# A change to a kernel

A Trainium2 kernel in raw Bass. Each change is traced through the code before it is run; then its result is given, and at the end why.

## The inputs

The reference program's inputs, by name, type and shape:

~~~text
x: float32 [2, 1024, 256]
ctx_1024: float32 [2, 64, 256]
mask_BxSxS2_ik1: int32 [2, 1024, 64]
L0_xattn_Wq: float32 [256, 256]
L0_xattn_bq: float32 [256]
L0_xattn_Wk: float32 [256, 256]
L0_xattn_bk: float32 [256]
L0_xattn_Wv: float32 [256, 256]
L0_xattn_bv: float32 [256]
L0_xattn_Wo: float32 [256, 256]
L0_xattn_bo: float32 [256]
L0_ffn_P_w: float32 [64, 256]
L0_ffn_U1: float32 [12, 64]
L0_ffn_U2: float32 [12, 64]
L0_ffn_U3: float32 [12, 64]
L0_ffn_W1: float32 [12, 256, 256]
L0_ffn_W2: float32 [12, 256, 256]
L0_ffn_b2: float32 [12, 256]
~~~

## The kernel

This version passes the check below. Parts that the changes do not touch are left out, as marked.

~~~python
from contextlib import ExitStack
import concourse.bass as bass
from concourse import mybir
ALU = mybir.AluOpType
ACT = mybir.ActivationFunctionType
AX_X = mybir.AxisListType.X
F32 = mybir.dt.float32
F32R = mybir.dt.float32r
BF16 = mybir.dt.bfloat16
I32 = mybir.dt.int32
U32 = mybir.dt.uint32
P = 128
MASKED = -2.0 ** 99
# ... lines 14 to 16 left out
def xattn_ffn_kernel(nc: bass.Bass, x, mask, ctx_t, wq_t, bq, wk_t, bk, wv_t, bv, wo_t, bo,
                     p_w, u_t, w1_t, w2_t, b2, out):
    BATCH, SEQ, D = x.shape
    KEYS = mask.shape[2]
    HEADS = 16
    DK = D // HEADS
    C = D // P
    TPB = SEQ // P
    T = BATCH * TPB
    EXPERTS = w1_t.shape[1]
    PAIRS = EXPERTS // 2
    ROUTES = 3 * EXPERTS
    HPC = P // DK
    HP = HEADS // 2
    VW = DK + 1
    CHUNKS = 2 * PAIRS
    RING = 3
    SCALE = float(DK) ** -0.5
    assert 2 * KEYS == P and C == 2 and EXPERTS % 2 == 0 and CHUNKS == T - 4
    def later(t, n):
        return not isinstance(t, int) or t >= n
    def slot1(t):
# ... lines 39 to 46 stand in the diff
    with ExitStack() as ctx:
        def sb(name, shape, dt=F32):
            return ctx.enter_context(nc.sbuf_tensor(name, shape, dt))
        def sem(name):
            return ctx.enter_context(nc.semaphore(name))
        x_all = sb("x_all", [P, T, D])
        mask_all = sb("mask_all", [P, T, KEYS], I32)
        ctx_sb = sb("ctx_sb", [P, C, BATCH * KEYS])
        wk_sb = sb("wk_sb", [P, C, D])
        wq_sb = sb("wq_sb", [P, C, D])
        wv_sb = sb("wv_sb", [P, C, D])
        wo_sb = sb("wo_sb", [P, C, D])
        bq_sb = sb("bq_sb", [P, C])
        bk_sb = sb("bk_sb", [P, C])
        bv_sb = sb("bv_sb", [P, D])
# ... lines 62 to 68 stand in the diff
        head_of = sb("head_of", [P, HPC])
        iota_e = sb("iota_e", [P, EXPERTS])
        minus_half = sb("minus_half", [P, 1])
# ... lines 72 to 74 left out
        ident_b = sb("ident_b", [P, P], BF16)
        mask_bias = sb("mask_bias", [P, T, KEYS], BF16)
        ctx_dup = sb("ctx_dup", [P, C, BATCH, 2, KEYS])
        kt = sb("kt", [P, C, BATCH * KEYS])
        kt_h = sb("kt_h", [P, C, BATCH * KEYS])
        kt_l = sb("kt_l", [P, C, BATCH * KEYS])
        kbd_h = sb("kbd_h", [P, C, BATCH, HPC, KEYS], F32R)
        kbd_l = sb("kbd_l", [P, C, BATCH, HPC, KEYS], F32R)
# ... lines 83 to 90 stand in the diff
        mean_var = sb("mean_var", [P, 2])
        var_eps = sb("var_eps", [P, 1])
        rstd = sb("rstd", [P, 1])
        xn = sb("xn", [P, D])
# ... lines 95 to 97 left out
        s_d = sb("s_d", [P, HEADS, KEYS])
        s_max = sb("s_max", [P, HEADS])
        prob = sb("prob", [P, HEADS, KEYS])
        prob_t = sb("prob_t", [P, HP, P])
        r_sum = sb("r_sum", [P, HEADS])
        a_n = sb("a_n", [P, D])
# ... lines 104 to 109 stand in the diff
        top = sb("top", [P, 3, 8])
        top_i = sb("top_i", [P, 3, 8], U32)
        top_d = sb("top_d", [P, 3, TOP_K])
        top_e = sb("top_e", [P, 3 * TOP_K])
        e_sum = sb("e_sum", [P, 3])
        e_rec = sb("e_rec", [P, 3])
        top_w = sb("top_w", [P, 3, TOP_K])
        at_e = sb("at_e", [P, 3, EXPERTS, TOP_K])
# ... lines 118 to 124 stand in the diff
        h = sb("h", [P, D])
        h_h = sb("h_h", [P, C, P], F32R)
        h_l = sb("h_l", [P, C, P], F32R)
        banks = ctx.enter_context(nc.psum_tensor("banks", [P, 8, 512], F32))
        ps_s = banks[:, 0:2, :].rearrange("p b (h k) -> p (b h) k", k=KEYS)
        ps_pt = banks[:, 2:4, :].rearrange("p b n -> p (b n)").rearrange("p (j t) -> p j t", t=P)
        ps_v = banks[:, 4, 0:HP * 2 * VW]
        ps_x = banks[:, 5, 0:D].rearrange("p (c t) -> p c t", c=C)
        ps_a = banks[:, 6, 0:D].rearrange("p (c t) -> p c t", c=C)
        ps_o = banks[:, 6, 0:D]
        ps_q = banks[:, 7, 0:D].rearrange("p (c t) -> p c t", c=C)
# ... lines 136 to 151 stand in the diff
        xb_ready = sem("xb_ready")
        bn_done, stats_ready, xn_ready = sem("bn_done"), sem("stats_ready"), sem("xn_ready")
        xt_done, xt_copied = sem("xt_done"), sem("xt_copied")
        q_done, q_hi, q_ready = sem("q_done"), sem("q_hi"), sem("q_ready")
        s_done, s_maxed, s_ready = sem("s_done"), sem("s_maxed"), sem("s_ready")
        p_ready, pt_done, pt_copied = sem("p_ready"), sem("pt_done"), sem("pt_copied")
        pv_done, sum_rec, a_ready = sem("pv_done"), sem("sum_rec"), sem("a_ready")
        at_done, a_hi, a_lo = sem("at_done"), sem("a_hi"), sem("a_lo")
        o_done, x2_ready = sem("o_done"), sem("x2_ready")
# ... lines 161 to 168 stand in the diff
        acc = sem("acc")
        h_ready, ht_done, h_hi, h_lo = sem("h_ready"), sem("ht_done"), sem("h_hi"), sem("h_lo")
        stored = sem("stored")
        x_dram = x.rearrange("b (p j) d -> b p j d", j=TPB)
        out_dram = out.rearrange("b (p j) d -> p b j d", j=TPB)
        mask_dram = mask.rearrange("b (p j) k -> b p j k", j=TPB)
        rows = lambda w: w.rearrange("(c p) n -> p c n", c=C)
        w_dram = [w.rearrange("(c p) e o -> p c (e o)", c=C) for w in (w1_t, w2_t)]
# ... lines 177 to 198 stand in the diff
                    sp.wait_ge(w_split, n - RING + 1)
                sp.dma_start(stage[:, n % RING, :, :],
                             w_dram[layer][:, :, pair * 2 * D:(pair + 1) * 2 * D]).then_inc(w_in[n % RING], 16)
            def store(b, j, sums):
                sp.wait_ge(acc, sums)
                sp.dma_start(out_dram[:, b, j, :], x_all[:, j + b * TPB, :]).then_inc(stored, 16)
            for b in range(BATCH):
                with sp.Fori(0, TPB if b < BATCH - 1 else TPB - 1) as j:
                    store(b, j, 2 * SUMS * j + (2 * SUMS * b * TPB + 3 * SUMS))
            store(BATCH - 1, TPB - 1, 2 * SUMS * T)
            sp.wait_ge(stored, 16 * T)
        @block.gpsimd
        def _(pool):
            pool.memset(ident[:, :], 0.0).then_inc(consts_set, 1)
            pool.memset(ones[:, :], 1.0).then_inc(consts_set, 1)
            pool.memset(head_of[:, :], 1.0).then_inc(consts_set, 1)
            pool.memset(minus_half[:, :], -0.5).then_inc(consts_set, 1)
            pool.memset(eps[:, :], LN_EPS).then_inc(consts_set, 1)
            pool.memset(euler[:, :], EULER).then_inc(consts_set, 1)
            pool.iota(iota_e[:, :], pattern=[[1, EXPERTS]], base=0, channel_multiplier=0,
                      allow_small_or_imprecise_dtypes=True).then_inc(consts_set, 1)
            pool.wait_ge(consts_set, 7)
            pool.affine_select(out=ident[:, :], in_=ident[:, :], compare_op=ALU.not_equal, fill=1.0, base=0,
                               pattern=[[-1, P]], channel_multiplier=1).then_inc(consts_set, 1)
            pool.affine_select(out=head_of[:, :], in_=head_of[:, :], compare_op=ALU.is_ge, fill=0.0, base=0,
                               pattern=[[-DK, HPC]], channel_multiplier=1).then_inc(consts_set, 1)
# ... lines 225 to 230 stand in the diff
                pool.wait_ge(var, t + 1)
                pool.tensor_tensor(rstd[:, :], var_eps[:, :], minus_half[:, :], ALU.pow).then_inc(out_sem, 1)
            def add_output_bias(t):
                pool.wait_ge(xn_ready, t + 1)
                pool.tensor_tensor(x_all[:, t, :], x_all[:, t, :], bo_sb[:, :], ALU.add).then_inc(xb_ready, 1)
            def split_weights(n, slot):
                pool.wait_ge(w_hi, n + 1)
                pool.tensor_tensor(w_l[:, n, :, :], stage[:, slot, :, :], w_h[:, n, :, :].bitcast(F32),
                                   ALU.subtract).then_inc(w_split, 1)
# ... lines 240 to 249 stand in the diff
                    split_weights(g * RING + r, r)
            for n in range(CHUNKS - RING, CHUNKS):
                if n < CHUNKS - 1:
                    attention(n + 5)
                else:
                    add_output_bias(T - 1)
                    inverse_deviation(0, stats2_ready, var2_ready, rstd2_ready)
                split_weights(n, n % RING)
            def exponentials(t):
# ... lines 259 to 270 stand in the diff
                    act.wait_ge(q_done, t)
                nc.scalar.activation(xn_t[:, :, :], ps_x, ACT.Copy).then_inc(xt_copied, 1)
            def q_high(t):
                act.wait_ge(q_done, t + 1)
                if later(t, 1):
                    act.wait_ge(s_done, t)
                for c in range(C):
                    nc.scalar.activation(q_h[:, c, :], ps_q[:, c, :], ACT.Identity,
                                         bias=bq_sb[:, c:c + 1]).then_inc(q_hi, 1)
            def exp_scores(t):
                act.wait_ge(s_ready, t + 1)
                if later(t, 1):
                    act.wait_ge(pt_done, 2 * t)
                nc.scalar.activation(prob[:, :, :], s_d[:, :, :], ACT.Exp).then_inc(p_ready, 1)
            def copy_pt(t):
                if later(t, 1):
                    act.wait_ge(pv_done, t)
                for half in range(2):
                    act.wait_ge(pt_done, 2 * t + half + 1)
                    j = half * HP // 2
                    nc.scalar.activation(prob_t[:, j:j + HP // 2, :], ps_pt[:, j:j + HP // 2, :],
                                         ACT.Copy).then_inc(pt_copied, 1)
            def a_high(t):
                act.wait_ge(at_done, t + 1)
# ... lines 295 to 310 stand in the diff
            copy_xt(3)
            def attention(t):
                copy_pt(t)
                a_high(t - 1)
                q_high(t + 2)
                exp_scores(t + 1)
            def split_weights(g, r):
                act.wait_ge(w_in[r], g * 16 + 16)
                nc.scalar.activation(w_h[:, g * RING + r, :, :], stage[:, r, :, :], ACT.Copy).then_inc(w_hi, 1)
            attention(1)
            copy_xt(4)
            with act.Fori(0, CHUNKS // RING - 1) as g:
                for r in range(RING):
                    attention(g * RING + (r + 2))
                    split_weights(g, r)
                    copy_xt(g * RING + (r + 5))
            for r in range(RING):
                attention(T - 2 - RING + r)
# ... lines 329 to 342 stand in the diff
            def copy_c3t(t):
                act.wait_ge(c3t_done, t + 1)
                nc.scalar.activation(c3_t[:, :], ps_c3, ACT.Copy).then_inc(c3t_copied, 1)
            def gelu(t, acc_count):
                act.wait_ge(acc, acc_count)
                if later(t, 1):
                    act.wait_ge(ht_done, t)
                nc.scalar.activation(h[:, :], h_in[:, :], ACT.Gelu).then_inc(h_ready, 1)
            gelu(0, SUMS)
            def experts(t):
# ... lines 353 to 359 stand in the diff
            h_high(T - 2)
            copy_c3t(T - 2)
            gelu(T - 1, SUMS * 2 * (T - 1))
# ... lines 363 to 365 left out
        def _(dve):
            def statistics(t, src, done, ready):
                dve.bn_stats(bn[:, :], src[:, t, :]).then_inc(done, 1)
# ... lines 369 to 371 left out
            def normalise(t, src, dst, rstd_sem, ready):
                dve.wait_ge(rstd_sem, t + 1)
                dve.tensor_scalar(dst[:, :], src[:, t, :], mean_var[:, 0:1], rstd[:, 0:1],
                                  ALU.subtract, ALU.mult).then_inc(ready, 1)
            def stats1(t):
                statistics(t, x_all, bn_done, stats_ready)
            def normalise1(t):
                if later(t, 1):
                    dve.wait_ge(xt_done, t)
                normalise(t, x_all, xn, rstd_ready, xn_ready)
# ... lines 382 to 384 left out
            def q_low(t):
# ... lines 386 to 388 left out
                for c in range(C):
                    ins = dve.scalar_tensor_tensor(out=q_l[:, c, :], in0=ps_q[:, c, :], scalar=bq_sb[:, c:c + 1],
                                                   in1=q_h[:, c, :].bitcast(F32), op0=ALU.add, op1=ALU.subtract)
                ins.then_inc(q_ready, 1)
# ... lines 393 to 395 left out
            def subtract_max(t):
# ... lines 397 to 399 left out
                dve.tensor_tensor(s_d[:, :, :], ps_s, s_max[:, :].unsqueeze(2).to_broadcast([P, HEADS, KEYS]),
                                  ALU.subtract).then_inc(s_ready, 1)
            def divide_by_sum(t):
                dve.wait_ge(pv_done, t + 1)
                pv = ps_v.rearrange("p (h v) -> p h v", v=VW)
                dve.reciprocal(r_sum[:, :], pv[:, :, DK]).then_inc(sum_rec, 1)
                dve.wait_ge(sum_rec, t + 1)
                if later(t, 1):
                    dve.wait_ge(at_done, t)
                dve.tensor_tensor(a_n[:, :].rearrange("p (h v) -> p h v", v=DK), pv[:, :, 0:DK],
                                  r_sum[:, :].unsqueeze(2).to_broadcast([P, HEADS, DK]),
                                  ALU.mult).then_inc(a_ready, 1)
            def a_low(t):
                dve.wait_ge(a_hi, t + 1)
                if later(t, 1):
                    dve.wait_ge(o_done, t)
                dve.tensor_tensor(a_l[:, :, :], ps_a, a_h[:, :, :].bitcast(F32), ALU.subtract).then_inc(a_lo, 1)
            def add_attention(t):
                dve.wait_ge(o_done, t + 1)
                dve.wait_ge(xb_ready, t + 1)
                o = ps_o_last if isinstance(t, int) and t == T - 1 else ps_o
                dve.tensor_tensor(x_all[:, t, :], o, x_all[:, t, :], ALU.add).then_inc(x2_ready, 1)
            dve.wait_ge(x_in[0], 16)
# ... lines 423 to 429 stand in the diff
            dve.wait_ge(kt_done, 1)
            for c in range(C):
                dve.tensor_scalar(kt[:, c, :], banks[:, 0, c * P:(c + 1) * P], bk_sb[:, c:c + 1], SCALE,
                                  ALU.add, ALU.mult).then_inc(setup_dve, 1)
            dve.wait_ge(setup_dve, 3)
# ... lines 435 to 458 stand in the diff
                for side in range(2):
                    r = slice(side * KEYS, (side + 1) * KEYS)
                    v = banks[r, 2 + b, 0:D].rearrange("p (j s v) -> p j s v", s=2, v=DK)[:, :, side, :]
# ... lines 462 to 468 stand in the diff
            normalise1(2)
            stats1(3)
            max_scores(1)
# ... lines 472 to 490 stand in the diff
                subtract_max(t + 1)
                a_low(t - 1)
                q_low(t + 2)
                normalise1(t + 3)
                divide_by_sum(t)
# ... lines 496 to 502 stand in the diff
            attention(T - 4)
            def xf_low(t):
                dve.wait_ge(xf_hi, t + 1)
                dve.tensor_tensor(xf_l[:, :, :], ps_t, xf_h[:, :, :].bitcast(F32), ALU.subtract).then_inc(xf_lo, 1)
            def h_low(t):
                dve.wait_ge(h_hi, t + 1)
                dve.tensor_tensor(h_l[:, :, :], ps_t, h_h[:, :, :].bitcast(F32), ALU.subtract).then_inc(h_lo, 1)
            def find_top(t):
                n = ROUTE_STEPS * t
                dve.wait_ge(z_done, t + 1)
                dve.tensor_copy(z_sb[:, :, :].rearrange("p r e -> p (r e)"), ps_z).then_inc(route, 1)
# ... lines 514 to 518 left out
                if later(t, 1):
                    dve.wait_ge(e_ready, t)
                dve.tensor_tensor(top_d[:, :, :], top[:, :, 0:TOP_K],
                                  top[:, :, 0:1].to_broadcast([P, 3, TOP_K]), ALU.subtract).then_inc(route, 1)
                for r in range(3):
                    dve.max_index(top_i[:, r, :], top[:, r, :], z_sb[:, r, :]).then_inc(route, 1)
            def combine_weights(t):
                n = ROUTE_STEPS * t + ROUTE_INDEX
                dve.wait_ge(route, n)
                dve.tensor_tensor(at_e[:, :, :, :],
                                  top_i[:, :, 0:TOP_K].unsqueeze(2).to_broadcast([P, 3, EXPERTS, TOP_K]),
                                  iota_e[:, :].unsqueeze(1).unsqueeze(3).to_broadcast([P, 3, EXPERTS, TOP_K]),
                                  ALU.is_equal).then_inc(route, 1)
# ... lines 532 to 537 left out
                dve.tensor_tensor(top_w[:, :, :], e, e_rec[:, :].unsqueeze(2).to_broadcast([P, 3, TOP_K]),
                                  ALU.mult).then_inc(route, 1)
                dve.wait_ge(route, n + 4)
                dve.tensor_tensor(w_at_e[:, :, :, :], at_e[:, :, :, :],
                                  top_w[:, :, :].unsqueeze(2).to_broadcast([P, 3, EXPERTS, TOP_K]),
                                  ALU.mult).then_inc(route, 1)
                dve.wait_ge(route, n + 5)
                if later(t, 1):
                    dve.wait_ge(c_moved, t)
                dve.tensor_reduce(c_new[:, :, :], w_at_e[:, :, :, :], AX_X, ALU.add).then_inc(route, 1)
            def move_weights(t):
                dve.wait_ge(route, ROUTE_STEPS * (t + 1))
                if later(t, 1):
                    dve.wait_ge(c3t_done, t)
                    dve.wait_ge(acc, SUMS * (2 * t + 1))
                dve.tensor_copy(c_cur[:, :, :], c_new[:, :, :]).then_inc(c_moved, 1)
            def sum_pair(slot, pair, weights, sums, added):
                dve.wait_ge(pair_done, PAIRS * slot + pair + 1)
                for e in (2 * pair, 2 * pair + 1):
                    product = banks[:, BANK[pair], (e % 2) * D:(e % 2 + 1) * D]
                    if pair == 0 and e >= added:
                        dve.tensor_scalar(sums[e % 2][:, :], product, weights[:, e:e + 1], None,
                                          ALU.mult).then_inc(acc, 1)
                        continue
                    if pair > 0:
                        dve.wait_ge(acc, SUMS * slot + e - 1)
                    dve.scalar_tensor_tensor(out=sums[e % 2][:, :], in0=product, scalar=weights[:, e:e + 1],
                                             in1=sums[e % 2][:, :], op0=ALU.mult, op1=ALU.add).then_inc(acc, 1)
# ... lines 566 to 579 stand in the diff
                dve.tensor_tensor(sum2[0][:, :], ps_y, x_all[:, t, :], ALU.add).then_inc(y_added, 1)
                dve.wait_ge(y_added, t + 1)
                dve.wait_ge(c_moved, t + 1)
            def layer2_pairs(t, pairs):
                for pair in pairs:
                    sum_pair(slot2(t), pair, c_cur[:, 1, :], sum2, 1)
                    if pair == PAIRS - 1:
                        last_sum(slot2(t), sum2, x_all[:, t, :])
            max_scores(T - 2)
            subtract_max(T - 2)
            statistics(0, x_all, bn2_done, stats2_ready)
            a_low(T - 4)
            q_low(T - 1)
# ... lines 593 to 602 stand in the diff
            add_attention(T - 3)
            combine_weights(0)
            normalise2(1)
            layer1_pairs(0, range(0, 2))
            a_low(T - 2)
            divide_by_sum(T - 1)
# ... lines 609 to 617 stand in the diff
            def experts(t, ahead=True):
                if ahead:
                    statistics(t + 2, x_all, bn2_done, stats2_ready)
                layer1_pairs(t + 1, range(0, 3))
                if ahead:
                    normalise2(t + 2)
                layer1_pairs(t + 1, range(3, 4))
                h_low(t)
                layer1_pairs(t + 1, range(4, PAIRS))
                start_layer2(t)
                layer2_pairs(t, range(0, 1))
                if ahead:
                    xf_low(t + 2)
# ... lines 631 to 633 left out
                layer2_pairs(t, range(4, PAIRS))
# ... lines 635 to 638 left out
            with dve.Fori(1, T - 2) as t:
# ... lines 640 to 643 left out
            layer2_pairs(T - 1, range(PAIRS))
        @block.tensor
        def _(pe):
            def split_product(dst, left, right):
                (lh, ll), (rh, rl) = left, right
                terms = [(c, a, b) for c in range(C) for a, b in ((lh, rh), (ll, rh), (lh, rl))]
                for i, (c, a, b) in enumerate(terms):
                    ins = pe.matmul(dst, a(c), b(c), start=(i == 0), stop=(i == len(terms) - 1))
                return ins
# ... lines 653 to 659 stand in the diff
                                        ctx_sb[:, c, :], start=(c == 0), stop=(c == C - 1))
                ins.then_inc(kt_done, 1)
            def values_project():
                pe.wait_ge(v_in, 16)
                pe.wait_ge(setup_dve, 1)
                for b in range(BATCH):
                    for c in range(C):
                        ins = pe.matmul(banks[:, 2 + b, 0:D], ctx_dup[:, c, b, :, :].rearrange("p s k -> p (s k)"),
# ... lines 668 to 674 stand in the diff
                ins.then_inc(g_done, 1)
            def transpose_x(t):
                pe.wait_ge(xn_ready, t + 1)
                if later(t, 1):
                    pe.wait_ge(xt_copied, t)
                for c in range(C):
                    ins = pe.transpose(ps_x[:, c, :], xn[:, c * P:(c + 1) * P], ident[:, :])
                ins.then_inc(xt_done, 1)
            def queries(t):
                pe.wait_ge(xt_copied, t + 1)
                if later(t, 1):
                    pe.wait_ge(q_ready, t)
                for m in range(C):
                    for c in range(C):
                        ins = pe.matmul(ps_q[:, m, :], wq_sb[:, c, m * P:(m + 1) * P], xn_t[:, c, :],
                                        start=(c == 0), stop=(c == C - 1))
                ins.then_inc(q_done, 1)
            def scores(t, b):
# ... lines 693 to 695 left out
                for c in range(C):
# ... lines 697 to 702 left out
                    ins = pe.matmul(banks[:, c, :], q_h[:, c, :], kl, start=False, stop=True)
                ins.then_inc(s_done, 1)
            def transpose_probs(t):
# ... lines 706 to 708 left out
                for half in range(2):
                    for j in range(half * HP // 2, (half + 1) * HP // 2):
                        ins = pe.transpose(ps_pt[:, j, :], prob[:, 2 * j:2 * j + 2, :].rearrange("p h k -> p (h k)"),
                                           ident[:, :])
                    ins.then_inc(pt_done, 1)
            def weigh_values(t, b):
                if later(t, 1):
                    pe.wait_ge(a_ready, t)
                for half in range(2):
                    pe.wait_ge(pt_copied, 2 * t + half + 1)
                    for j in range(half * HP // 2, (half + 1) * HP // 2):
                        ins = pe.matmul(ps_v[:, j * 2 * VW:(j + 1) * 2 * VW], prob_t[:, j, :], v_ext[:, b, j, :],
                                        start=True, stop=True)
                ins.then_inc(pv_done, 1)
            def transpose_a(t):
                pe.wait_ge(a_ready, t + 1)
                if later(t, 1):
                    pe.wait_ge(x2_ready, t)
                for c in range(C):
                    ins = pe.transpose(ps_a[:, c, :], a_n[:, c * P:(c + 1) * P], ident[:, :])
                ins.then_inc(at_done, 1)
            def output_project(t):
                pe.wait_ge(a_lo, t + 1)
                o = ps_o_last if isinstance(t, int) and t == T - 1 else ps_o
                split_product(o, (whole(a_h), whole(a_l)), (whole(wo_h), whole(wo_l))).then_inc(o_done, 1)
            def transpose_xf(t):
                pe.wait_ge(xf_ready, t + 1)
                if later(t, 2):
                    pe.wait_ge(h_lo, t - 1)
                else:
                    pe.wait_ge(xf_lo if t else xt_copied, 1 if t else T)
                for c in range(C):
# ... lines 741 to 766 stand in the diff
                        pe.wait_ge(acc, SUMS * slot - SUMS + 2 * pair + 2)
                    n = layer * PAIRS + pair
# ... lines 769 to 788 stand in the diff
            transpose_x(3)
            pe.wait_ge(setup_dve, SETUP)
            def attention(t, b, b_next):
                scores(t + 1, b_next)
                transpose_probs(t)
                transpose_a(t - 1)
# ... lines 795 to 802 stand in the diff
            attention(T - 3, BATCH - 1, BATCH - 1)
            transpose_xf(0)
            scores(T - 1, BATCH - 1)
            transpose_probs(T - 2)
            transpose_a(T - 3)
            logits(0)
            weigh_values(T - 2, BATCH - 1)
            output_project(T - 3)
            pe.wait_ge(w_split, PAIRS)
            pe.wait_ge(s_ready, T)
            expert_pairs(0, range(0, 2), xf_parts, 0)
            transpose_probs(T - 1)
            transpose_a(T - 2)
            weigh_values(T - 1, BATCH - 1)
            output_project(T - 2)
            expert_pairs(0, range(2, 4), xf_parts, 0)
            transpose_a(T - 1)
            expert_pairs(0, range(4, 5), xf_parts, 0)
            pe.wait_ge(a_lo, T)
            expert_pairs(0, range(5, PAIRS), xf_parts, 0)
            transpose_xf(1)
            output_project(T - 1)
            logits(1)
            pe.wait_ge(w_split, CHUNKS)
            def experts(t, ahead=True):
                expert_pairs(slot1(t + 1), range(0, 3), xf_parts, 0)
                transpose_h(t)
                transpose_c3(t)
                expert_pairs(slot1(t + 1), range(3, PAIRS), xf_parts, 0)
                expert_bias(t)
# ... lines 833 to 838 left out
                expert_pairs(slot2(t), range(3, PAIRS), h_parts, 1)
            experts(0)
            with pe.Fori(1, T - 2) as t:
# ... lines 842 to 883 left out
~~~

## The check

Each version is built for the chip and then run in the instruction-level simulator with its race detector on. The run must end, and the outputs must be finite and agree with the reference within bounds. A version can fail by a data race, a semaphore race, a deadlock, NaN or inf, wrong values, a read of memory that it has not written, or a refusal by the build. The simulator fills memory that was never written with NaN and refuses most reads of bytes that still belong to an earlier tile.

## Change 1, to the kernel above

~~~diff
--- before.py
+++ after.py
@@ -39,8 +39,11 @@
         return 0 if isinstance(t, int) and t == 0 else 2 * t - 1
     def slot2(t):
         return 2 * T - 1 if isinstance(t, int) and t == T - 1 else 2 * t + 2
-    KBD = 5 + 2 * C * BATCH
-    SETUP = KBD + 9 + 4 * BATCH
+    KBD = 5 + 2 * C
+    V_SET = KBD + 2 * BATCH
+    SETUP = V_SET + 1
+    FIRST = 2
+    ROW = 32
     SUMS = EXPERTS + 1
     BANK = (0, 1, 2, 3, 4, 6)
     ROUTE_Z, ROUTE_TOP, ROUTE_EXP, ROUTE_INDEX, ROUTE_STEPS = 1, 4, 5, 8, 14
@@ -62,7 +65,7 @@
         bo_sb = sb("bo_sb", [P, D])
         pw_sb = sb("pw_sb", [p_w.shape[0], D])
         u_sb = sb("u_sb", [p_w.shape[0], ROUTES])
-        b2_sb = sb("b2_sb", [EXPERTS, D])
+        b2_sb = sb("b2_sb", [3 * ROW, D])
         stage = sb("stage", [P, RING, C, 2 * D])
         ident = sb("ident", [P, P])
         ones = sb("ones", [P, P])
@@ -83,8 +86,8 @@
         v_ext = sb("v_ext", [P, BATCH, HP, 2 * VW])
         wo_h = sb("wo_h", [P, C, D], F32R)
         wo_l = sb("wo_l", [P, C, D], F32R)
-        g_h = sb("g_h", [P, C, ROUTES], F32R)
-        g_l = sb("g_l", [P, C, ROUTES], F32R)
+        g = sb("g", [P, C, ROUTES])
+        b2_hhl = sb("b2_hhl", [3 * ROW, D], F32R)
         w_h = sb("w_h", [P, CHUNKS, C, 2 * D], F32R)
         w_l = sb("w_l", [P, CHUNKS, C, 2 * D], F32R)
         bn = sb("bn", [P, 6])
@@ -104,6 +107,7 @@
         a_h = sb("a_h", [P, C, P], F32R)
         a_l = sb("a_l", [P, C, P], F32R)
         xf = sb("xf", [P, D])
+        xf_t = sb("xf_t", [P, C, P])
         xf_h = sb("xf_h", [P, C, P], F32R)
         xf_l = sb("xf_l", [P, C, P], F32R)
         z_sb = sb("z_sb", [P, 3, EXPERTS])
@@ -118,7 +122,8 @@
         w_at_e = sb("w_at_e", [P, 3, EXPERTS, TOP_K])
         c_new = sb("c_new", [P, 3, EXPERTS])
         c_cur = sb("c_cur", [P, 3, EXPERTS])
-        c3_t = sb("c3_t", [EXPERTS, P])
+        c3_hlh = sb("c3_hlh", [P, 3, ROW])
+        c3_t = sb("c3_t", [3 * ROW, P], F32R)
         sum1 = [sb(f"sum1_{i}", [P, D]) for i in range(2)]
         sum2 = [sb(f"sum2_{i}", [P, D]) for i in range(2)]
         h_in = sb("h_in", [P, D])
@@ -136,16 +141,20 @@
         ps_o_last = banks[:, 7, P:P + D]
         ps_g = banks[:, 6, 0:C * ROUTES].rearrange("p (c r) -> p c r", c=C)
         ps_t = banks[:, 5, 0:D].rearrange("p (c t) -> p c t", c=C)
-        ps_c3 = banks[0:EXPERTS, 7, 0:P]
+        ps_c3 = banks[0:3 * ROW, 7, 0:P]
         ps_y = banks[:, 7, P:P + D]
         ps_z = banks[:, 7, P + D:P + D + ROUTES]
-        x_in = [sem(f"x_in{b}") for b in range(BATCH)]
-        k_in, q_in, mask_in, v_in, o_in, ffn_in = (sem(n) for n in ("k_in", "q_in", "mask_in", "v_in", "o_in", "ffn_in"))
+        x_in = [sem(f"x_in{i}") for i in range(3)]
+        k_in, q_in, v_in, o_in, ffn_in = (sem(n) for n in ("k_in", "q_in", "v_in", "o_in", "ffn_in"))
+        mask_in = [sem(f"mask_in{b}") for b in range(BATCH)]
+        ctx_in, bq_in = sem("ctx_in"), sem("bq_in")
         w_in = [sem(f"w_in{r}") for r in range(RING)]
         bv_in, bo_in = sem("bv_in"), sem("bo_in")
         consts_set = sem("consts_set")
         setup_dve = sem("setup_dve")
         kt_done, v_done, g_done = sem("kt_done"), sem("v_done"), sem("g_done")
+        ident_b_set, wo_hi, wo_lo = sem("ident_b_set"), sem("wo_hi"), sem("wo_lo")
+        mask_set, kbd1_set, b2_set = sem("mask_set"), sem("kbd1_set"), sem("b2_set")
         w_hi = sem("w_hi")
         w_split = sem("w_split")
         var_ready, rstd_ready = sem("var_ready"), sem("rstd_ready")
@@ -161,8 +170,9 @@
         bn2_done, stats2_ready, xf_ready = sem("bn2_done"), sem("stats2_ready"), sem("xf_ready")
         var2_ready, rstd2_ready = sem("var2_ready"), sem("rstd2_ready")
         xft_done, xf_hi, xf_lo = sem("xft_done"), sem("xf_hi"), sem("xf_lo")
+        xf_copied = sem("xf_copied")
         z_done, route, e_ready = sem("z_done"), sem("route"), sem("e_ready")
-        c_moved = sem("c_moved")
+        c_moved, c3_hi, c3_lo = sem("c_moved"), sem("c3_hi"), sem("c3_lo")
         c3t_done, c3t_copied, y_done = sem("c3t_done"), sem("c3t_copied"), sem("y_done")
         y_added = sem("y_added")
         pair_done = sem("pair_done")
@@ -177,22 +187,19 @@
         block = ctx.enter_context(nc.Block())
         @block.sync
         def _(sp):
-            sp.dma_start(x_all[:, 0:TPB, :], x_dram[0]).then_inc(x_in[0], 16)
-            sp.dma_start(ctx_sb[:, :, :], rows(ctx_t)).then_inc(k_in, 16)
+            sp.dma_start(x_all[:, 0:FIRST, :], x_dram[0][:, 0:FIRST, :]).then_inc(x_in[0], 16)
             sp.dma_start(wk_sb[:, :, :], rows(wk_t)).then_inc(k_in, 16)
-            sp.dma_start(bk_sb[:, :], bk).then_inc(k_in, 16)
             sp.dma_start(wq_sb[:, :, :], rows(wq_t)).then_inc(q_in, 16)
-            sp.dma_start(bq_sb[:, :], bq).then_inc(q_in, 16)
-            sp.dma_start(x_all[:, TPB:T, :], x_dram[1]).then_inc(x_in[1], 16)
             for b in range(BATCH):
-                sp.dma_start(mask_all[:, b * TPB:(b + 1) * TPB, :], mask_dram[b]).then_inc(mask_in, 16)
+                sp.dma_start(mask_all[:, b * TPB:(b + 1) * TPB, :], mask_dram[b]).then_inc(mask_in[b], 16)
             sp.dma_start(wv_sb[:, :, :], rows(wv_t)).then_inc(v_in, 16)
-            sp.dma_start(bv_sb[:, :], bv.partition_broadcast(P)).then_inc(bv_in, 16)
-            sp.dma_start(bo_sb[:, :], bo.partition_broadcast(P)).then_inc(bo_in, 16)
+            sp.dma_start(x_all[:, FIRST:TPB, :], x_dram[0][:, FIRST:TPB, :]).then_inc(x_in[1], 16)
             sp.dma_start(wo_sb[:, :, :], rows(wo_t)).then_inc(o_in, 16)
             sp.dma_start(pw_sb[:, :], p_w).then_inc(ffn_in, 16)
             sp.dma_start(u_sb[:, :], u_t).then_inc(ffn_in, 16)
-            sp.dma_start(b2_sb[:, :], b2).then_inc(ffn_in, 16)
+            for i in range(3):
+                sp.dma_start(b2_sb[i * ROW:i * ROW + EXPERTS, :], b2).then_inc(ffn_in, 16)
+            sp.dma_start(x_all[:, TPB:T, :], x_dram[1]).then_inc(x_in[2], 16)
             for n in range(CHUNKS):
                 layer, pair = n // PAIRS, n % PAIRS
                 if n >= RING:
@@ -225,6 +232,11 @@
             pool.wait_ge(consts_set, 9)
             pool.affine_select(out=head_of[:, :], in_=head_of[:, :], compare_op=ALU.is_ge, fill=0.0, base=DK - 1,
                                pattern=[[DK, HPC]], channel_multiplier=-1).then_inc(consts_set, 1)
+            pool.memset(v_ext[:, :, :, :], 0.0).then_inc(consts_set, 1)
+            pool.wait_ge(consts_set, 11)
+            for side in range(2):
+                pool.memset(v_ext[side * KEYS:(side + 1) * KEYS, :, :, side * VW + DK], 1.0).then_inc(consts_set, 1)
+            pool.wait_ge(consts_set, 13)
             def inverse_deviation(t, stats, var, out_sem):
                 pool.wait_ge(stats, t + 1)
                 pool.tensor_tensor(var_eps[:, :], mean_var[:, 1:2], eps[:, :], ALU.add).then_inc(var, 1)
@@ -240,10 +252,42 @@
             def attention(t):
                 inverse_deviation(t, stats_ready, var_ready, rstd_ready)
                 add_output_bias(t - 1)
+            def mask_keys(b):
+                pool.wait_ge(mask_in[b], 16)
+                pool.tensor_scalar(mask_bias[:, b * TPB:(b + 1) * TPB, :], mask_all[:, b * TPB:(b + 1) * TPB, :],
+                                   0, MASKED, ALU.is_equal, ALU.mult).then_inc(mask_set, 1)
+            def place_keys(c):
+                for dst, src in ((kbd_h, kt_h), (kbd_l, kt_l)):
+                    pool.tensor_tensor(dst[:, c, 1, :, :],
+                                       src[:, c, KEYS:2 * KEYS].unsqueeze(1).to_broadcast([P, HPC, KEYS]),
+                                       head_of[:, :].unsqueeze(2).to_broadcast([P, HPC, KEYS]),
+                                       ALU.mult).then_inc(kbd1_set, 1)
             inverse_deviation(0, stats_ready, var_ready, rstd_ready)
+            inverse_deviation(1, stats_ready, var_ready, rstd_ready)
+            mask_keys(0)
+            inverse_deviation(2, stats_ready, var_ready, rstd_ready)
             pool.wait_ge(bo_in, 16)
-            for t in range(1, 5):
-                attention(t)
+            add_output_bias(0)
+            add_output_bias(1)
+            pool.wait_ge(setup_dve, 5)
+            place_keys(0)
+            attention(3)
+            place_keys(1)
+            mask_keys(1)
+            attention(4)
+            pool.wait_ge(wo_hi, 1)
+            pool.tensor_tensor(wo_l[:, :, :], wo_sb[:, :, :], wo_h[:, :, :].bitcast(F32),
+                               ALU.subtract).then_inc(wo_lo, 1)
+            pool.memset(b2_hhl[:, :].bitcast(F32), 0.0).then_inc(b2_set, 1)
+            pool.memset(c3_hlh[:, :, :], 0.0).then_inc(b2_set, 1)
+            pool.wait_ge(b2_set, 2)
+            pool.wait_ge(ffn_in, 80)
+            for i in range(3):
+                r = slice(i * ROW, i * ROW + EXPERTS)
+                pool.tensor_copy(b2_hhl[r, :], b2_sb[r, :]).then_inc(b2_set, 1)
+            pool.wait_ge(b2_set, 5)
+            pool.tensor_tensor(b2_hhl[r, :], b2_sb[r, :], b2_hhl[r, :].bitcast(F32), ALU.subtract).then_inc(b2_set, 1)
+            pool.wait_ge(b2_set, 6)
             with pool.Fori(0, CHUNKS // RING - 1) as g:
                 for r in range(RING):
                     attention(g * RING + (r + 5))
@@ -259,12 +303,33 @@
                 pool.wait_ge(route, ROUTE_STEPS * t + ROUTE_EXP)
                 pool.tensor_tensor(top_e[:, :], euler[:, :], top_d[:, :, :].rearrange("p r k -> p (r k)"),
                                    ALU.pow).then_inc(e_ready, 1)
+            def split_c3(t):
+                pool.wait_ge(c_moved, t + 1)
+                if later(t, 1):
+                    pool.wait_ge(c3t_done, t)
+                pool.tensor_tensor(c3_hlh[:, 0:3:2, 0:EXPERTS].bitcast(F32R),
+                                   c_cur[:, 2:3, :].to_broadcast([P, 2, EXPERTS]),
+                                   ones[:, 0:2 * EXPERTS].rearrange("p (k e) -> p k e", k=2),
+                                   ALU.mult).then_inc(c3_hi, 1)
+                pool.wait_ge(c3_hi, t + 1)
+                pool.tensor_tensor(c3_hlh[:, 1, 0:EXPERTS], c_cur[:, 2, :], c3_hlh[:, 0, 0:EXPERTS],
+                                   ALU.subtract).then_inc(c3_lo, 1)
             exponentials(0)
-            with pool.Fori(1, T) as t:
+            inverse_deviation(1, stats2_ready, var2_ready, rstd2_ready)
+            exponentials(1)
+            split_c3(0)
+            with pool.Fori(2, T) as t:
                 inverse_deviation(t, stats2_ready, var2_ready, rstd2_ready)
                 exponentials(t)
+                split_c3(t - 1)
+            split_c3(T - 1)
         @block.scalar
         def _(act):
+            act.dma_start(ctx_sb[:, :, :], rows(ctx_t)).then_inc(ctx_in, 16)
+            act.dma_start(bk_sb[:, :], bk).then_inc(ctx_in, 16)
+            act.dma_start(bq_sb[:, :], bq).then_inc(bq_in, 16)
+            act.dma_start(bv_sb[:, :], bv.partition_broadcast(P)).then_inc(bv_in, 16)
+            act.dma_start(bo_sb[:, :], bo.partition_broadcast(P)).then_inc(bo_in, 16)
             def copy_xt(t):
                 act.wait_ge(xt_done, t + 1)
                 if later(t, 1):
@@ -295,16 +360,23 @@
                 if later(t, 1):
                     act.wait_ge(o_done, t)
                 nc.scalar.activation(a_h[:, :, :], ps_a, ACT.Copy).then_inc(a_hi, 1)
-            def xf_high(t):
+            def xf_parts(t):
                 act.wait_ge(xft_done, t + 1)
                 nc.scalar.activation(xf_h[:, :, :], ps_t, ACT.Copy).then_inc(xf_hi, 1)
-            act.wait_ge(q_in, 32)
+                if later(t, 1):
+                    act.wait_ge(z_done, t)
+                nc.scalar.activation(xf_t[:, :, :], ps_t, ACT.Copy).then_inc(xf_copied, 1)
+            act.wait_ge(consts_set, 8)
+            nc.scalar.activation(ident_b[:, :], ident[:, :], ACT.Copy).then_inc(ident_b_set, 1)
             copy_xt(0)
+            act.wait_ge(bq_in, 16)
             q_high(0)
             copy_xt(1)
             q_high(1)
             exp_scores(0)
             copy_xt(2)
+            act.wait_ge(o_in, 16)
+            nc.scalar.activation(wo_h[:, :, :], wo_sb[:, :, :], ACT.Copy).then_inc(wo_hi, 1)
             copy_pt(0)
             q_high(2)
             exp_scores(1)
@@ -329,14 +401,14 @@
                 split_weights(CHUNKS // RING - 1, r)
                 if r < RING - 1:
                     copy_xt(T + 1 - RING + r)
-            xf_high(0)
+            xf_parts(0)
             copy_pt(T - 2)
             a_high(T - 3)
             exp_scores(T - 1)
             copy_pt(T - 1)
             a_high(T - 2)
             a_high(T - 1)
-            xf_high(1)
+            xf_parts(1)
             def h_high(t):
                 act.wait_ge(ht_done, t + 1)
                 nc.scalar.activation(h_h[:, :, :], ps_t, ACT.Copy).then_inc(h_hi, 1)
@@ -353,7 +425,7 @@
                 h_high(t)
                 copy_c3t(t)
                 gelu(t + 1, SUMS * 2 * (t + 1))
-                xf_high(t + 2)
+                xf_parts(t + 2)
             experts(0)
             with act.Fori(1, T - 2) as t:
                 experts(t)
@@ -423,7 +495,7 @@
             stats1(0)
             normalise1(0)
             stats1(1)
-            dve.wait_ge(k_in, 48)
+            dve.wait_ge(ctx_in, 32)
             dve.tensor_copy(ctx_dup[:, :, :, :, :],
                             ctx_sb[:, :, :].rearrange("p c (b k) -> p (c b) k", b=BATCH).unsqueeze(2)
                             .to_broadcast([P, C * BATCH, 2, KEYS])).then_inc(setup_dve, 1)
@@ -435,24 +507,19 @@
             dve.tensor_copy(kt_h[:, :, :].bitcast(F32R), kt[:, :, :]).then_inc(setup_dve, 1)
             dve.wait_ge(setup_dve, 4)
             dve.tensor_tensor(kt_l[:, :, :], kt[:, :, :], kt_h[:, :, :], ALU.subtract).then_inc(setup_dve, 1)
+            normalise1(1)
             dve.wait_ge(setup_dve, 5)
             dve.wait_ge(consts_set, 10)
-            for b in range(BATCH):
-                for c in range(C):
-                    for dst, src in ((kbd_h, kt_h), (kbd_l, kt_l)):
-                        dve.tensor_tensor(dst[:, c, b, :, :],
-                                          src[:, c, b * KEYS:(b + 1) * KEYS].unsqueeze(1).to_broadcast([P, HPC, KEYS]),
-                                          head_of[:, :].unsqueeze(2).to_broadcast([P, HPC, KEYS]),
-                                          ALU.mult).then_inc(setup_dve, 1)
-            dve.wait_ge(mask_in, 32)
-            dve.tensor_scalar(mask_bias[:, :, :], mask_all[:, :, :], 0, MASKED, ALU.is_equal,
-                              ALU.mult).then_inc(setup_dve, 1)
-            dve.tensor_copy(ident_b[:, :], ident[:, :]).then_inc(setup_dve, 1)
+            for c in range(C):
+                for dst, src in ((kbd_h, kt_h), (kbd_l, kt_l)):
+                    dve.tensor_tensor(dst[:, c, 0, :, :],
+                                      src[:, c, 0:KEYS].unsqueeze(1).to_broadcast([P, HPC, KEYS]),
+                                      head_of[:, :].unsqueeze(2).to_broadcast([P, HPC, KEYS]),
+                                      ALU.mult).then_inc(setup_dve, 1)
             q_low(0)
-            normalise1(1)
+            dve.wait_ge(x_in[1], 16)
             stats1(2)
-            dve.memset(v_ext[:, :, :, :], 0.0).then_inc(setup_dve, 1)
-            dve.wait_ge(setup_dve, KBD + 3)
+            dve.wait_ge(consts_set, 13)
             dve.wait_ge(bv_in, 16)
             dve.wait_ge(v_done, 1)
             for b in range(BATCH):
@@ -462,7 +529,6 @@
                     bias = bv_sb[r, :].rearrange("p (j s v) -> p j s v", s=2, v=DK)[:, :, side, :]
                     dve.tensor_tensor(v_ext[r, b, :, side * VW:side * VW + DK], v, bias,
                                       ALU.add).then_inc(setup_dve, 1)
-                    dve.memset(v_ext[r, b, :, side * VW + DK], 1.0).then_inc(setup_dve, 1)
             max_scores(0)
             subtract_max(0)
             q_low(1)
@@ -472,19 +538,9 @@
             subtract_max(1)
             q_low(2)
             normalise1(3)
-            dve.wait_ge(o_in, 16)
-            dve.tensor_copy(wo_h[:, :, :], wo_sb[:, :, :]).then_inc(setup_dve, 1)
+            dve.wait_ge(g_done, 1)
+            dve.tensor_copy(g[:, :, :], ps_g).then_inc(setup_dve, 1)
             divide_by_sum(0)
-            dve.wait_ge(setup_dve, KBD + 12)
-            dve.tensor_tensor(wo_l[:, :, :], wo_sb[:, :, :], wo_h[:, :, :].bitcast(F32),
-                              ALU.subtract).then_inc(setup_dve, 1)
-            dve.wait_ge(g_done, 1)
-            for c in range(C):
-                dve.tensor_copy(g_h[:, c, :], ps_g[:, c, :]).then_inc(setup_dve, 1)
-            dve.wait_ge(setup_dve, KBD + 15)
-            for c in range(C):
-                dve.tensor_tensor(g_l[:, c, :], ps_g[:, c, :], g_h[:, c, :].bitcast(F32),
-                                  ALU.subtract).then_inc(setup_dve, 1)
             stats1(4)
             def attention(t):
                 max_scores(t + 1)
@@ -496,7 +552,7 @@
                 add_attention(t - 1)
             attention(1)
             stats1(5)
-            dve.wait_ge(x_in[1], 16)
+            dve.wait_ge(x_in[2], 16)
             with dve.Fori(2, T - 4) as t:
                 attention(t)
                 stats1(t + 4)
@@ -566,14 +622,14 @@
             def last_sum(slot, sums, dst):
                 dve.wait_ge(acc, SUMS * slot + EXPERTS)
                 dve.tensor_tensor(dst, sums[0][:, :], sums[1][:, :], ALU.add).then_inc(acc, 1)
-            def layer1_pairs(t, pairs):
+            def layer1_pairs(t, pairs, last=True):
                 for pair in pairs:
                     if pair == 0:
                         dve.wait_ge(route, ROUTE_STEPS * (t + 1))
                     if pair == 0 and later(t, 1):
                         dve.wait_ge(h_ready, t)
                     sum_pair(slot1(t), pair, c_new[:, 0, :], sum1, 0)
-                    if pair == PAIRS - 1:
+                    if pair == PAIRS - 1 and last:
                         last_sum(slot1(t), sum1, h_in[:, :])
             def start_layer2(t):
                 dve.wait_ge(y_done, t + 1)
@@ -593,10 +649,10 @@
             normalise(0, x_all, xf, rstd2_ready, xf_ready)
             divide_by_sum(T - 3)
             add_attention(T - 4)
+            xf_low(0)
             max_scores(T - 1)
             subtract_max(T - 1)
             a_low(T - 3)
-            xf_low(0)
             statistics(1, x_all, bn2_done, stats2_ready)
             find_top(0)
             divide_by_sum(T - 2)
@@ -609,9 +665,10 @@
             add_attention(T - 2)
             layer1_pairs(0, range(2, 3))
             a_low(T - 1)
-            layer1_pairs(0, range(3, PAIRS))
+            layer1_pairs(0, range(3, PAIRS), last=False)
             xf_low(1)
             add_attention(T - 1)
+            last_sum(0, sum1, h_in[:, :])
             find_top(1)
             move_weights(0)
             combine_weights(1)
@@ -653,7 +710,8 @@
             def whole(w):
                 return lambda c: w[:, c, :]
             def keys_project():
-                pe.wait_ge(k_in, 48)
+                pe.wait_ge(k_in, 16)
+                pe.wait_ge(ctx_in, 32)
                 for m in range(C):
                     for c in range(C):
                         ins = pe.matmul(banks[:, 0, m * P:(m + 1) * P], wk_sb[:, c, m * P:(m + 1) * P],
@@ -668,7 +726,7 @@
                                         wv_sb[:, c, :], start=(c == 0), stop=(c == C - 1))
                 ins.then_inc(v_done, 1)
             def router_weights():
-                pe.wait_ge(ffn_in, 48)
+                pe.wait_ge(ffn_in, 80)
                 for c in range(C):
                     ins = pe.matmul(ps_g[:, c, :], pw_sb[:, c * P:(c + 1) * P],
                                     u_sb[:, :], start=True, stop=True)
@@ -741,26 +799,30 @@
                     ins = pe.transpose(ps_t[:, c, :], xf[:, c * P:(c + 1) * P], ident[:, :])
                 ins.then_inc(xft_done, 1)
             def logits(t):
-                pe.wait_ge(xf_lo, t + 1)
+                pe.wait_ge(xf_copied, t + 1)
                 if later(t, 2):
                     pe.wait_ge(y_added, t - 1)
                 elif t == 1:
                     pe.wait_ge(x2_ready, T)
-                split_product(ps_z, (whole(xf_h), whole(xf_l)), (whole(g_h), whole(g_l))).then_inc(z_done, 1)
+                for c in range(C):
+                    ins = pe.matmul(ps_z, xf_t[:, c, :], g[:, c, :], start=(c == 0), stop=(c == C - 1))
+                ins.then_inc(z_done, 1)
             def transpose_h(t):
                 pe.wait_ge(h_ready, t + 1)
-                pe.wait_ge(xf_lo, min(t + 2, T) if isinstance(t, int) else t + 2)
+                n = min(t + 2, T) if isinstance(t, int) else t + 2
+                pe.wait_ge(xf_lo, n)
+                pe.wait_ge(xf_copied, n)
                 for c in range(C):
                     ins = pe.transpose(ps_t[:, c, :], h[:, c * P:(c + 1) * P], ident[:, :])
                 ins.then_inc(ht_done, 1)
             def transpose_c3(t):
-                pe.wait_ge(c_moved, t + 1)
+                pe.wait_ge(c3_lo, t + 1)
                 if later(t, 1):
                     pe.wait_ge(y_added, t)
-                pe.transpose(ps_c3, c_cur[:, 2, :], ident[:, :]).then_inc(c3t_done, 1)
+                pe.transpose(ps_c3, c3_hlh[:, :, :].rearrange("p k r -> p (k r)"), ident[:, :]).then_inc(c3t_done, 1)
             def expert_bias(t):
                 pe.wait_ge(c3t_copied, t + 1)
-                pe.matmul(ps_y, c3_t[:, :], b2_sb[:, :], start=True, stop=True).then_inc(y_done, 1)
+                pe.matmul(ps_y, c3_t[:, :], b2_hhl[:, :], start=True, stop=True).then_inc(y_done, 1)
             def expert_pairs(slot, pairs, left, layer):
                 for pair in pairs:
                     if later(slot, 1):
@@ -769,20 +831,22 @@
                     split_product(banks[:, BANK[pair], :], left,
                                   (lambda c: w_h[:, n, c, :], lambda c: w_l[:, n, c, :])).then_inc(pair_done, 1)
             xf_parts, h_parts = (whole(xf_h), whole(xf_l)), (whole(h_h), whole(h_l))
-            pe.wait_ge(consts_set, 10)
+            pe.wait_ge(consts_set, 8)
             transpose_x(0)
             keys_project()
-            pe.wait_ge(q_in, 32)
+            pe.wait_ge(q_in, 16)
             queries(0)
             transpose_x(1)
             values_project()
-            pe.wait_ge(setup_dve, KBD + 2)
+            pe.wait_ge(setup_dve, KBD)
+            pe.wait_ge(mask_set, 1)
+            pe.wait_ge(ident_b_set, 1)
             scores(0, 0)
             queries(1)
             router_weights()
             transpose_x(2)
             scores(1, 0)
-            pe.wait_ge(setup_dve, KBD + 3 + 4 * BATCH)
+            pe.wait_ge(setup_dve, V_SET)
             transpose_probs(0)
             queries(2)
             weigh_values(0, 0)
@@ -795,8 +859,12 @@
                 queries(t + 2)
                 weigh_values(t, b)
                 output_project(t - 1)
+            pe.wait_ge(wo_lo, 1)
             attention(1, 0, 0)
             transpose_x(4)
+            pe.wait_ge(kbd1_set, 2 * C)
+            pe.wait_ge(mask_set, BATCH)
+            pe.wait_ge(b2_set, 6)
             with pe.Fori(2, T - 3) as t:
                 attention(t, t // TPB, (t + 1) // TPB)
                 transpose_x(t + 3)
~~~

### Trace

1. Hunks in order.
- Constants: KBD, V_SET, SETUP, FIRST, ROW.
- SBUF: `b2_sb`, `b2_hhl` and `c3_t` get 96 rows; `g` replaces `g_h`/`g_l`; `xf_t` and `c3_hlh` are new.
- PSUM: `ps_c3` covers partitions 0:96 of bank 7.
- Semaphores: x_in, mask_in, ctx_in, bq_in, ident_b_set, wo_hi/lo, mask_set, kbd1_set, b2_set, xf_copied, c3_hi/lo.
- SP: loads reordered and split. ACT: five loads, `ident_b`, `wo_h`, `xf_parts`.
- Pool: `v_ext` constants, masks, batch-1 keys, `wo_l`, `b2_hhl`, `split_c3`.
- DVE: setup reduced, `xf_low(0)` earlier, first `last_sum` later.
- PE: new waits, fp32 logits on `xf_t`/`g`, stacked expert bias.

2. Sizes. BANK gives PAIRS=6, so EXPERTS=12, CHUNKS=12, T=16; BATCH=2, TPB=8. `setup_dve`: ctx_dup 1, kt 3, kt_h 4, kt_l 5, four batch-0 key writes 9 = KBD, four value writes 13 = V_SET, g 14 = SETUP. `consts_set`: 7, then 8 (ident), 9, 10, `v_ext` zero 11, ones 13. Waits at 8, 10, 11 and 13 match, since only Pool's FIFO queue increments it.

3. Loads. `x_in[0]` covers tiles 0-1 before stats1(0); `x_in[1]` is awaited before stats1(2), `x_in[2]` before the loop's first stats1(6). `k_in` 16 and `ctx_in` 32 precede keys_project; DVE's own `ctx_in` wait covers `bk_sb`. `bq_in` precedes q_high. `ffn_in` is 2+3 loads = 80, awaited by both PE and Pool. Each wait is for the full count.

4. Is space exceeded? Growth is 1024+1024+384-288 = 2144 bytes. Large items: w_h+w_l 98304, x_all 16384, kbd 16384, stage 12288, s_d+prob+prob_t 12288, four projection weights 8192, mask_all 4096. With the rest, taking omitted declarations at likely widths, the sum is about 211,200 of about 212,800 bytes. TOP_K is in left-out lines, so the total is not firm: 2 or 4 fits, 8 might not. A small risk remains.

5. Keys, masks and values. Pool's `place_keys` waits `setup_dve` 5, after kt_l. PE waits `kbd1_set` 4 and `mask_set` 2 before the loop, whose first use of batch 1 is scores(8). Earlier scores use batch 0, behind KBD and mask_set 1. Pool fills `v_ext` to `consts_set` 13, DVE waits 13 before adding values, and PE waits V_SET. Both sets of writes are ordered before weigh_values(0).

6. Is `mean_var` overwritten early? DVE order is stats1(0), normalise1(0), stats1(1), normalise1(1), stats1(2) and so on. Each normalise waits for `rstd_ready`, set after Pool's read. This closes.

7. Start-up deadlock? Pool reaches wo_l after inverse_deviation(4), which needs stats1(4). DVE reaches that after g_done and divide_by_sum(0). PE issues weigh_values(0) before `pe.wait_ge(wo_lo, 1)`, and ACT writes `wo_h` after copy_xt(2), before copy_pt(0). PE transpose_x(2) needs normalise1(2), hence q_low(1), hence queries(1), which PE issued earlier. No cycle. Bank 6: `g` is copied before SETUP, and transpose_a(0) is later.

8. Expert bias. `b2_hhl` is zeroed, bands 0, 32 and 64 get the rounded copy, then `r`, still 64:76, becomes b2 minus its rounded value. `c3_hlh` holds high, low, high. The product is hi·hi + lo·hi + hi·lo. Padding is zero on both sides, so unwritten rows of `b2_sb` are never read. b2_set 6 precedes PE's loop.
The zero memset goes through `.bitcast(F32)`; whether the builder objects to that under a float32r operand the Trainium skill does not say. Zero itself is exact.

9. `split_c3` hazards. c3_hi waits c3t_done t before overwriting. PE waits c3_lo t+1. Does move_weights(t) overwrite `c_cur` under Pool? It waits `c3t_done` t; transpose_c3(t-1) waited `c3_lo` t. Closed. First trips: exponentials(1) follows find_top(1), then split_c3(0) takes c_moved 1 from move_weights(0), before DVE experts(0). inverse_deviation(2) then meets statistics(2) at the start of experts(0). The last, split_c3(15), takes c_moved 16. The loop's move_weights line is left out; nothing printed closes a cycle.

10. Bank 7, now three quadrants for c3. copy_c3t(0) follows transpose_c3(0), which follows c_moved 1, itself after DVE's find_top(1). PE writes ps_y only after `c3t_copied`. The wider read stays ordered.

11. Bank 5, `xf_parts`. ACT writes `xf_h` from `ps_t` and increments xf_hi, then reads `ps_t` again into `xf_t`. DVE's xf_low waits only for xf_hi, then reads `ps_t`. May both read together? Nothing orders them. PSUM (Trainium skill) says that ScalarE and VectorE reads of one bank and quadrant at once collide on hardware. In the simulator two reads of the same bytes change nothing, and whether its detector treats read against read as a bank conflict is not shown. This is the main risk.

12. Later writes to bank 5. transpose_xf(1) waits xf_lo 1 only, but PE's earlier logits(0) waited xf_copied 1. transpose_h(t) waits both xf_lo and xf_copied at t+2, and transpose_xf(t≥2) waits h_lo. No write overtakes the second read. `xf_t` reuse waits z_done; z_done 1 comes from logits(0), ahead of xf_parts(1).

13. Moved DVE work. xf_low(0) needs transpose_xf(0), which PE issues after attention(13); that needs only DVE work already done. last_sum(0) still raises acc from 12 to 13 before any later sum, and the intervening add_attention(15) depends on no gelu. Closed.

14. Weighing. Counts, values and ordering of conflicting accesses close. The riskiest new access is ACT's second read of `ps_t`; against writers it is closed by `pe.wait_ge(xf_copied, n)`, but against DVE's read nothing orders it. If the check counts concurrent reads of one bank, the fault is B; space and the float32r memset come after. A pass is the likelier forecast.

Verdict before the run: it passes the check (chance of passing: 64 in 100).

### Result

The version failed with a data race.

~~~text
PsumBankConflict: PSUM bank conflict (core 0): DVE READ(banks) and the earlier Activation READ(banks) both use PSUM bank 5, partitions 0-31, and nothing orders them: the earlier instruction is Activation instruction #125 and engine DVE is only synchronized with Activation instructions through #124.
Prior Instruction I-611 : ACT Activation out=[dt.float32@xf_t_set:[[256, 128], [1, 256]]] in=[dt.float32@banks_set+2560:[[4096, 128], [1, 256]], 0, 1, 0] func=ActivationFunctionType.Copy  update:S[xf_copied]++1
Current Instruction I-916 : DVE TensorTensor wait:S[xf_hi]>=1 out=[dt.float32r@xf_l_set:[[256, 128], [1, 256]]] in=[dt.float32@banks_set+2560:[[4096, 128], [1, 256]], dt.float32@xf_h_set:[[256, 128], [1, 256]]] op=AluOpType.subtract  update:S[xf_lo]++1
  F
~~~

## Trying a fix

Step 11 found this: Activation #125 (I-611) is the `xf_t` copy that raises `xf_copied`, while DVE I-916 is `xf_low(0)`, released by `xf_hi` and synchronized only through #124. Both read bank 5. `xf_low` must also wait for `xf_copied`.

~~~diff
--- before.py
+++ after.py
@@ -560,4 +560,5 @@
             def xf_low(t):
                 dve.wait_ge(xf_hi, t + 1)
+                dve.wait_ge(xf_copied, t + 1)
                 dve.tensor_tensor(xf_l[:, :, :], ps_t, xf_h[:, :, :].bitcast(F32), ALU.subtract).then_inc(xf_lo, 1)
             def h_low(t):
~~~

The added wait places every `xf_low(t)` behind both ACT reads of `ps_t`. For t = 0 the copy has no `z_done` wait; for t = 1 it needs `logits(0)`, which waits only for `xf_copied` 1. Later copies need `logits(t - 1)`, released by `y_added` t - 2 or, for t = 2, `x2_ready` T, both earlier on DVE. No cycle appears in printed lines. Left-out loop bodies and a second hidden fault remain the risk. Chance of passing: 83 in 100.

The patched version failed with a data race.

~~~text
RaceCondition: Single-core race (core 0)
READ(xf_l) without proper synchronization with prior op WRITE(xf_l) which is DVE instruction #282, but this READ is only synchronized with DVE instructions through #281.
Prior Instruction I-1094 : DVE TensorTensor wait:S[xf_copied]>=3 out=[dt.float32r@xf_l_set:[[256, 128], [1, 256]]] in=[dt.float32@banks_set+2560:[[4096, 128], [1, 256]], dt.float32@xf_h_set:[[256, 128], [1, 256]]] op=AluOpType.subtract  update:S[xf_lo]++1
Current Instruction I-2102 :  PE Matmult out=[dt.float32@banks_set:[[4096, 128], [1, 512]]] in=[dt.float32r@w_h_set:[[12288, 128], [1, 512]], dt.float32r@xf_l_set:[[256, 128], [1, 128]]] start_tensor_calc=False stop_tensor_calc=False tile_size=(128, 128) tile_position=(0, 0) 
~~~

### A second try, on top of the first

The bank 5 fault is gone; another one that it hid now shows. The prior line is DVE #282, I-1094: its wait `xf_copied` >= 3 makes it `xf_low(2)`, which raises `xf_lo` to 3. The current line is PE's I-2102, a layer-1 product reading `xf_l`, synchronized only through #281. The fault is in `expert_pairs(slot1(t + 1), range(0, 3), xf_parts, 0)` at t = 1. The change took `xf_lo` out of `logits`, whose wait for t + 1 had covered these reads. `transpose_h(0)` waits only for `xf_lo` 2, and `transpose_h(1)`, which waits for 3, comes after the three pairs. PE needs `xf_lo` t + 2 before them. A wait there, rather than in `logits`, leaves the fp32 logits free of the split. The pairs of tile 0 follow `s_ready` T, raised after `xf_low(0)`.

~~~diff
--- before.py
+++ after.py
@@ -895,4 +895,5 @@
             pe.wait_ge(w_split, CHUNKS)
             def experts(t, ahead=True):
+                pe.wait_ge(xf_lo, t + 2)
                 expert_pairs(slot1(t + 1), range(0, 3), xf_parts, 0)
                 transpose_h(t)
~~~

The wait orders every layer-1 read of `xf_l` for tile t + 1 after `xf_low(t + 1)`. At t = 0 it asks for 2, already reached before `x2_ready` T; at t = T - 2 it asks for T, the final count. DVE reaches `xf_low(t + 1)` after layer-2 pair 0 of tile t - 1, whose product PE issued earlier, so no cycle appears. Likely positions of the left-out transpose and logits calls, and other hidden orderings, carry the remaining risk. Chance of passing: 84 in 100.

The patched version passed the check.

The run confirms that both orders hold in the simulator; the patched version was not run on a chip. The two waits cure the faults. Given up is any start of `xf_low` before the `xf_t` copy ends, with its `z_done` wait. "must also wait for `xf_copied`" is too strong: a wait for `xf_lo` before that copy would also order the reads. That PE issued the layer-2 product earlier, the call at T - 2, and where PE calls `logits` for tiles from 2 on, rest on left-out lines.

## Why change 1 failed

Two different engines may not touch one PSUM bank and partition quadrant without an order between them, reads against reads included. The message and the Trainium skill's PSUM page both state it. In the passing kernel `xf_high` was ACT's only read of what `transpose_xf` had written to `ps_t`, so `xf_hi` covered it.

The second rule is that a read in SBUF has to be ordered after another engine's write of the data it uses, by the reader's own wait or by a chain of waits. Before the change, `pe.wait_ge(xf_lo, t + 1)` in `logits` gave PE that order for its later layer-1 products, since PE runs in queue order. The waits put in its place, on `xf_copied`, follow ACT's copy and say nothing of DVE's write to `xf_l`.

A chip would be harmed when the PSUM reads overlap: the page measured `PSUM_COLLISION` and wrong data for ScalarE and VectorE reads. Not run on a chip here.

The trace in hindsight. Step 11 named the exact pair and found no order between the reads: "Nothing orders them." It then discounted this with "In the simulator two reads of the same bytes change nothing, and whether its detector treats read against read as a bank conflict is not shown."

That leaned towards a detector concerned only with bytes changing. The PSUM page counts reads against reads as a collision, which made a failure the forecast to give before the run.

Step 14 repeated the error by calling a pass likelier after an unordered pair had been established. Its "Counts, values and ordering of conflicting accesses close" also missed the second fault: no step asked what else the `xf_lo` wait removed from `logits` had protected. Step 12 looked at writes to bank 5 and at reuse of `xf_t`, not at PE's reads of `xf_l`; the patched version needed a wait for those too. The per-partition growth of 2144 bytes in step 4 recounts correctly, and space was not what failed.

To carry over. When a change adds a second PSUM read after the increment another engine waits on, check that the added read is ordered, before or after, against that engine's accesses of the same bank and quadrant. On trn2 two engines' unordered reads of one bank and quadrant are already a conflict. When a change replaces a wait, list every later access on that engine that the old wait protected.
